# A change to a kernel

A Trainium2 kernel in raw Bass. Each change is traced through the code before it is run; then its result is given, and at the end why.

## The inputs

From the reference program:

~~~python
kernel_name = 'mk_macaron_d1_jaxref_r4_18c11b'
_drawn_inputs = setup_inputs
def setup_inputs(seed: int=0):
    np.random.seed(seed)
    _w = jnp.asarray
    def _L0_attn_setup():
        import jax, jax.numpy as jnp
        import numpy as np
        import math
        E, N, K, R = (256, 16, 4, 64)
        B, L = (2, 512)
        key = jax.random.key(seed)
        ks = jax.random.split(key, 8)
        gn = lambda k, sh, sc: jax.random.normal(k, sh, dtype=jnp.float32) * sc
        W_z = gn(ks[0], (E, E), E ** (-0.5))
        W_params = gn(ks[1], (R + 2 * N, E), E ** (-0.5))
        conv_w = gn(ks[2], (E, 1, K), 0.5)
        dt_std = R ** (-0.5) * 0.1
        W_dt = jax.random.uniform(ks[3], (E, R), jnp.float32, -dt_std, dt_std)
        b_dt = jnp.full((E,), math.log(math.expm1(0.001)), dtype=jnp.float32)
        A_log = jnp.tile(jnp.log(jnp.arange(1, N + 1, dtype=jnp.float32))[None, :], (E, 1))
        D = jnp.ones((E,), dtype=jnp.float32)
        W_out = gn(ks[4], (E, E), E ** (-0.5))
        x = jax.random.normal(ks[5], (B, L, E), dtype=jnp.float32)
        return dict(x=x, W_z=W_z, W_params=W_params, conv_w=conv_w, W_dt=W_dt, b_dt=b_dt, A_log=A_log, D=D, W_out=W_out)
    _L0_attn_in = _L0_attn_setup()
    def _L0_ffn_setup():
        import jax, jax.numpy as jnp
        import numpy as np
        DIM = 256
        HIDDEN = 768
        SCALE = 1.0 / 127.0
        def _dequant(w_int, dtype):
            return w_int.astype(dtype) * jnp.asarray(SCALE, dtype)
        key = jax.random.key(seed)
        k_x, k_g, k_u, k_d = jax.random.split(key, 4)
        x = jax.random.normal(k_x, (4, 512, DIM), dtype=jnp.float32)
        w_gate = jax.random.randint(k_g, (HIDDEN, DIM), -127, 128, dtype=jnp.int32)
        w_up = jax.random.randint(k_u, (HIDDEN, DIM), -127, 128, dtype=jnp.int32)
        w_down = jax.random.randint(k_d, (DIM, HIDDEN), -127, 128, dtype=jnp.int32)
        return {'x': x, 'w_gate': w_gate, 'w_up': w_up, 'w_down': w_down}
    _L0_ffn_in = _L0_ffn_setup()
    _d = {'L0_attn_x': _L0_attn_in['x'], 'L0_attn_W_z': _L0_attn_in['W_z'], 'L0_attn_W_params': _L0_attn_in['W_params'], 'L0_attn_conv_w': _L0_attn_in['conv_w'], 'L0_attn_W_dt': _L0_attn_in['W_dt'], 'L0_attn_b_dt': _L0_attn_in['b_dt'], 'L0_attn_A_log': _L0_attn_in['A_log'], 'L0_attn_D': _L0_attn_in['D'], 'L0_attn_W_out': _L0_attn_in['W_out'], 'L0_ffn_w_gate': _L0_ffn_in['w_gate'], 'L0_ffn_w_up': _L0_ffn_in['w_up'], 'L0_ffn_w_down': _L0_ffn_in['w_down']}
    _x0 = _d['L0_attn_x']
    _d['L0_attn_x'] = jax.random.normal(jax.random.fold_in(jax.random.key(seed), 1), (16, 1024, 256), dtype=_x0.dtype)
    del _x0
    return _d
def setup_inputs(seed=0):
    import zlib
    import numpy as np
    out = dict(_drawn_inputs(seed))
    spreads = {'L0_attn_b_dt': (-6.907255172729492, 0.6), 'L0_attn_D': (1.0, 0.6)}
    factors = {'L0_attn_W_z': 8.0,
     'L0_attn_W_params': 8.0,
     'L0_attn_conv_w': 8.0,
     'L0_attn_W_dt': 8.0,
     'L0_attn_A_log': 8.0,
     'L0_attn_W_out': 8.0}
    for name, (base, spread) in spreads.items():
        noise = np.random.default_rng([zlib.crc32(name.encode()), seed]).standard_normal(out[name].shape)
        drawn = base * np.exp(spread * noise) if base else spread * noise
        out[name] = jnp.asarray(drawn.astype(out[name].dtype))
    for name, factor in factors.items():
        out[name] = (out[name] * factor).astype(out[name].dtype)
    return out
~~~

## The kernel

This version passes the check below. Parts that the changes do not touch are left out, as marked.

~~~python
from contextlib import ExitStack
import numpy as np
import concourse.bass as bass
from concourse import mybir
ALU = mybir.AluOpType
ACT = mybir.ActivationFunctionType
AX_X = mybir.AxisListType.X
F32 = mybir.dt.float32
F32R = mybir.dt.float32r
F16 = mybir.dt.float16
I32 = mybir.dt.int32
P = 128
B, L, E = 16, 1024, 256
HID = 768
N, KW, R = 16, 4, 64
EH = E // P
CH = 512
NC = L // CH
TJ = CH // P
HM = HID // P
AHEAD, DECAYS = 2, 4
TERMS = 2
HIDS = 3
TANHS = 4
BANKS = 6
EPS = 1e-5
A_MIN = 1e-5
XS = 1024.0
Q = 127.0
GATE_HALF = 0.5 / (XS * Q)
H_SCALE = 0.25 / (XS * Q) ** 2
OUT_SCALE = 1.0 / Q
C_ROW, CD_ROW = 64, 96
PROWS = CD_ROW + N
LOOP_FROM, LOOP_TO = 2, 14
AT = {
    "gate": [0.87], "op": [3.88, 3.99, 4.08, 4.42], "ra": [3.44, 4.99, 5.66, 6.46], "dn1": [8.69, 8.72, 15.44, 15.85],
    "rs1": [8.8, 8.9, 16.04, 16.05], "dn2": [22.12, 22.8, 29.25, 31.79], "rs2": [22.88, 23.43, 32.25, 33.28],
    "ln3": [5.25, 9.94], "lr3": [5.75, 9.69], "lx3": [8.74, 12.06], "T3": [9.26, 14.82], "Te3": [9.38, 14.95],
    "Ts3": [11.21, 14.82], "Tl3": [11.26, 15.37], "ln2": [9.7, 16.14], "lr2": [9.64, 15.45], "lx2": [11.19, 17.3],
    "T2": [11.62, 17.93], "Te2": [14.99, 18.7], "ln1": [20.5, 27.62], "lr1": [20.62, 29.25], "lx1": [23.62, 32],
    "T1": [30, 33.76], "Te1": [28.38, 33.37], "Ts1": [30.2, 36.33], "Tl1": [29.38, 42.76], "pm": [18.57, 19.3],
    "pe": [19.2, 19.49], "pl": [20.37], "cv": [19.75, 21.88, 25.25, 26.62], "thcv": [20.44, 22.13, 25.18, 26.25],
    "us": [21.74, 22.69, 26.36, 27.07], "u0": [28.38], "dt": [20.75, 20.12, 24.07, 25.57], "da": [21.5, 20.5, 25.2, 26.07],
    "dl": [22.62, 22.88, 27.57, 27.57], "dp": [22.68, 23.62, 27.64, 28.95], "dt0": [31.18],
    "rm": [26.38, 27.89, 28.38, 30.38], "ai": [29.38, 28.45, 29.75, 34.84], "z": [4.56, 5.69, 4.56, 6.44],
    "thz": [5.68, 5.06, 4.31, 5.68], "zs": [6.56, 6.8, 5.56, 6.68], "gu1": [-2, 7], "gu2": [14, 21], "st": [30, 33.37],
    "ld": [12.51, 14.25], "d": [36.49, 38.99],
    "bc": [-0.1, 0.9, 1.15, 0.9, 1.15, 0.9, 0.9, 0.9, 1.02, 0.9, 0.9, 0.9, 1.52, 0.9, 0.9, 0.9], "cm": [1.4], "ex": [0.02],
}
PACE = {"gu1": 0.9, "gu2": 0.95}
LAGS = {"th": 0.23, "sh": 0.93, "hi": 1.94, "lo": 2.21}
def steps(b):
    ssm, ffn1, ffn2, ln1 = 0 <= b < B, 0 <= b + 1 < B, 0 <= b - 1 < B, 1 <= b + 2 < B
    out = []
    def put(name, i, *ev):
        out.append((AT[name][i], len(out), ev))
    def rows(f, bt):
        for c in range(NC):
            for kind in ("ln", "lr", "lx", "T", "Te") + (("Ts", "Tl") if f != 2 else ()):
                put(f"{kind}{f}", c, kind, f, bt, c)
    def hidden(f, bt):
        for c in range(NC):
            for m in range(HM):
                q = AT[f"gu{f}"][c] + m * PACE[f"gu{f}"]
                for lag, ev in ((0, ("gu",)), (LAGS["th"], ("th", "gu")), (LAGS["sh"], ("sh",)), (LAGS["hi"], ("hi",)),
                                (LAGS["lo"], ("lo",))):
                    out.append((q + lag, len(out), ev + (f, bt, c, m)))
    def down(f, bt):
        for c in range(NC):
            for jp in range(2):
                put(f"dn{f}", 2 * c + jp, "dn", f, bt, c, jp)
                put(f"rs{f}", 2 * c + jp, "rs", f, bt, c, jp)
    if ssm:
        for q in range(2 * N):
            out.append((q, -1, ("scan", b, q // EH, q % EH)))
            out.append((q + AT["cm"][0], len(out), ("cm", b, q // EH, q % EH)))
        for s in range(N):
            out.append((EH * s + AT["bc"][s], len(out), ("bc", b, s)))
        for h in range(EH):
            for c in range(NC):
                put("z", EH * h + c, "z", b, h, c)
                put("thz", EH * h + c, "th", "z", b, h, c)
                put("zs", EH * h + c, "zs", b, h, c)
    for q in range(2 * N):
        row, slot = (b, q + AHEAD) if q + AHEAD < 2 * N else (b + 1, q + AHEAD - 2 * N)
        if 0 <= row < B:
            out.append((q + AT["ex"][0], len(out), ("ex", row, slot // EH, slot % EH)))
    if ffn2:
        put("gate", 0, "gate", b - 1)
        for jp in range(2 * NC):
            put("op", jp, "op", b - 1, jp)
            put("ra", jp, "ra", b - 1, jp)
        rows(3, b - 1)
        hidden(2, b - 1)
        down(2, b - 1)
        for c in range(NC):
            put("st", c, "st", b - 1, c)
    if ffn1:
        hidden(1, b + 1)
        down(1, b + 1)
        rows(2, b + 1)
        for c in range(NC):
            put("pm", c, "pm", b + 1, c)
            put("pe", c, "pe", b + 1, c)
        put("pl", 0, "pl", b + 1)
        for h in range(EH):
            for c in range(NC):
                i = EH * h + c
                put("cv", i, "cv", b + 1, h, c)
                put("thcv", i, "th", "cv", b + 1, h, c)
                put("us", i, "us", b + 1, h, c)
                for kind in ("dt", "da", "dl", "dp", "rm", "ai"):
                    put(kind, i, kind, b + 1, h, c)
            put("d", h, "d", b + 1, h)
        put("u0", 0, "u0", b + 1)
        put("dt0", 0, "dt0", b + 1)
# ... lines 118 to 126 left out
class Counts:
    def __init__(self):
        self.at, self.bank, self.prev, self.total, self.was = {}, {}, {}, {}, {}
        last = {}
        self.slope = {}
        count, jobs, order = {}, 0, {}
        for b in range(-1, B + 1):
            for ev in steps(b):
                kind = ev[0]
                if kind == "T" and ev[1] != 2:
                    self.was[ev] = last.get(("gu", ev[3]))
                elif kind == "hi":
                    self.was[ev] = last.get("dn")
                elif kind == "lx":
                    self.was[ev] = last.get("T")
                if kind in ("lx", "T"):
                    assert last.get("row", "T") != kind, "rows are normalised and transposed in turns"
                    last["row"] = kind
                if kind == "gu":
                    last["gu", ev[3]] = ev + ("up",)
                elif kind == "dn":
                    last["dn"] = ev
                elif kind == "T":
                    last["T"] = ev + (EH - 1,)
                for job in self.jobs(ev):
# ... lines 152 to 163 left out
        one, two = self.total[LOOP_FROM - 1], self.total[LOOP_FROM + 1]
# ... lines 165 to 168 left out
    def jobs(ev):
        kind = ev[0]
        if kind == "gu":
            return [ev + ("gate",), ev + ("up",)]
        if kind == "T":
            return [ev + (h,) for h in range(EH)]
        return [ev] if kind in ("dn", "op", "z", "pm", "cv", "dt", "rm") else []
    @staticmethod
    def increments(ev):
        kind = ev[0]
# ... lines 179 to 181 left out
            return [("xhi", EH)] if ev[1] != 2 else []
        if kind == "cm":
            return [("weighted", 1), ("summed", 1)]
        one = {"bc": "c_spread", "gate": "gated", "pe": "c_high", "u0": "u_first", "dt0": "dt_first", "ai": "acc_begun",
               "d": "du", "da": "sp_exp", "dl": "sp_ln", "dp": "sp_sum", "th": "tanh", "hi": "hi",
               "lo": "lo", "lr": "rstd", "Ts": "lowered", "lx": "normed", "ex": "decay", "scan": "scanned"}
        if kind in one:
            return [(one[kind], {"gate": EH, "da": 2, "dp": 3, "dl": 3, "lr": 4, "Ts": EH}.get(kind, 1))]
        if kind in ("ld", "st"):
            return [(f"{kind}{ev[2]}", 16)]
        return []
def macaron_kernel(nc, x, W_z, W_params, conv_w, W_dt, b_dt, A_log, D, W_out, w_gate, w_up, w_down, out):
    K = Counts()
    with ExitStack() as ctx:
        def sb(name, shape, dt=F32):
            return ctx.enter_context(nc.sbuf_tensor(name, shape, dt))
        def sem(name):
            return ctx.enter_context(nc.semaphore(name))
# ... lines 200 to 212 left out
        hid_hi = sb("hid_hi", [P, HM, CH], F16)
        hid_lo = sb("hid_lo", [P, HM, CH], F16)
        zs = sb("zs", [P, EH, L])
        u = [sb(f"u{i}", [P, EH, 2 + L]) for i in range(2)]
        du = sb("du", [P, EH, L])
        dt = [sb(f"dt{i}", [P, EH, 1 + L]) for i in range(2)]
        params = sb("params", [P, L])
        c_parts = [sb(f"c_parts{i}", [P, L], F32R) for i in range(2)]
        ring = sb("ring", [P, DECAYS + 2 + TERMS, L])
        decay, g, cg = ring[:, 0:DECAYS, :], ring[:, DECAYS:DECAYS + 2, :], ring[:, DECAYS + 2:DECAYS + 2 + TERMS, :]
        acc = [sb(f"acc{i}", [P, EH, L]) for i in range(2)]
# ... lines 224 to 256 left out
        st_p, st_dt = flat[:, o:o + E], flat[:, o + E:o + E + EH * R]
        work = [ctx.enter_context(nc.psum_tensor(f"work{i}", [P, CH], F32)) for i in range(BANKS)]
        c_bank = ctx.enter_context(nc.psum_tensor("c_bank", [P, L], F32))
        ready = [sem(f"bank_ready{i}") for i in range(BANKS)]
        free = [sem(f"bank_free{i}") for i in range(BANKS)]
        S = {s: sem(s) for s in K.slope}
        w_landed, w_set, w_turned, w_kept = sem("w_landed"), sem("w_set"), sem("w_turned"), sem("w_kept")
        s_ident, s_exp, s_set, s_flag, s_fix = sem("s_ident"), sem("s_exp"), sem("s_set"), sem("s_flag"), sem("s_fix")
        def wait(eng, what, step, turn, less=0, apart=False):
            if (what, step) not in K.at:
                return
            s, n = K.at[what, step]
            n -= less
            if what in ("ready", "free"):
                s, slope = (ready if what == "ready" else free)[s], K.bank_slope
            else:
                s, slope = S[s], K.slope[s]
            if turn is not None:
                n = eng.to_reg(turn * slope + n) if apart else turn * slope + n
                if apart:
                    eng.wait_ge(s_set, 1)
            eng.wait_ge(s, n)
        def wait_before(eng, what, step, back, turn):
            before = K.prev[what, step]
            if len(before) >= back:
                wait(eng, what, before[-back], turn)
        def bank(job):
            return work[K.bank[job]]
        def done(job):
            return ready[K.bank[job]]
        def freed(job):
            return free[K.bank[job]]
        def parts(eng, part):
            for b in range(-1, LOOP_FROM):
                part(b, None)
            with eng.Fori(0, (LOOP_TO - LOOP_FROM) // 2) as turn:
                for b in (LOOP_FROM, LOOP_FROM + 1):
                    part(b, turn)
            for b in range(LOOP_TO, B + 1):
                part(b, None)
        def row(b, turn):
            return b if turn is None else turn * 2 + b
# ... lines 299 to 317 left out
            def part(b, turn):
                for ev in steps(b):
                    if ev[0] == "ld":
                        _, bt, c = ev
                        wait(sp, "free", ("dn", 1, bt - 1, c, 1), turn)
                        src = x[row(bt, turn)].rearrange("(c j p) e -> c p j e", c=NC, p=P)[c]
                        sp.dma_start(x_in[:, c * TJ:(c + 1) * TJ, :], src).then_inc(S[f"ld{c}"], 16)
                    elif ev[0] == "st":
                        _, bt, c = ev
                        wait(sp, "free", ("dn", 2, bt, c, 1), turn)
                        dst = out[row(bt, turn)].rearrange("(c j p) e -> c p j e", c=NC, p=P)[c]
                        sp.dma_start(dst, x_fin[:, c * TJ:(c + 1) * TJ, :]).then_inc(S[f"st{c}"], 16)
# ... lines 330 to 333 left out
        def _(pe):
# ... lines 335 to 337 left out
            def turn_group(blocks):
                nonlocal n
                if n >= BANKS:
                    pe.wait_ge(w_kept, n - BANKS + 1)
                for i, src in enumerate(blocks):
                    k, m = src.shape
                    last = pe.transpose(work[n % BANKS][0:m, i * P:i * P + k], src, ident[0:k, 0:k])
                last.then_inc(w_turned, 1)
                n += 1
# ... lines 347 to 362 left out
            def part(b, turn):
                def take(job):
                    s, n = K.at["free", job]
                    if n > 1:
                        n -= 1
                        pe.wait_ge(free[s], n if turn is None else turn * K.bank_slope + n)
                    return bank(job)
                for ev in steps(b):
# ... lines 371 to 401 left out
                    elif kind == "dn":
                        _, f, bt, c, jp = ev
                        wait(pe, "lo", ("lo", f, bt, c, HM - 1), turn)
                        dst = take(ev)
                        for j in range(2):
# ... lines 407 to 411 left out
                        last.then_inc(done(ev), 1)
                    elif kind == "op":
                        _, bt, jp = ev
                        wait(pe, "gated", ("gate", bt), turn)
                        dst = take(ev)
                        for j in range(2):
                            t = (2 * jp + j) * P
# ... lines 419 to 453 left out
                    elif kind == "rm":
                        _, bt, h, c = ev
                        wait(pe, "c_high", ("pe", bt, c), turn)
                        dst = take(ev)
                        pe.matmul(dst[:], inv_a_t[CD_ROW:CD_ROW + N, h * P:(h + 1) * P],
                                  params[CD_ROW:CD_ROW + N, c * CH:(c + 1) * CH],
                                  start=True, stop=True).then_inc(done(ev), 1)
                    elif kind == "bc":
                        _, bt, s = ev
                        wait(pe, "free", ("pm", bt, NC - 1), turn)
                        if s:
                            wait(pe, "weighted", ("cm", bt, s - 1, EH - 1), turn)
                        else:
                            wait(pe, "weighted", ("cm", bt - 1, N - 1, EH - 1), turn)
                        for c in range(NC):
                            last = pe.matmul(c_bank[:, c * CH:(c + 1) * CH], pick[C_ROW:P, s:s + 1].to_broadcast([P - C_ROW, P]),
                                             c_parts[bt % 2][C_ROW:P, c * CH:(c + 1) * CH], start=True, stop=True)
                        last.then_inc(S["c_spread"], 1)
            parts(pe, part)
        @block.scalar
        def _(act):
            act.wait_ge(w_landed, 16 * 11)
            nc.scalar.activation(a_coef[:], a_coef[:], ACT.Exp).then_inc(s_exp, 1)
            act.wait_ge(w_kept, groups)
            act.wait_ge(s_set, 1)
            def part(b, turn):
                for ev in steps(b):
# ... lines 481 to 521 left out
                    elif kind == "hi":
                        _, f, bt, c, m = ev
                        wait(act, "free", ("gu",) + ev[1:] + ("up",), turn)
                        if m == 0:
                            wait(act, "ready", K.was[ev], turn)
                        slot = K.at["hi", ev][1] % HIDS
                        nc.scalar.activation(hid_hi[:, m, :], hid[:, slot, :], ACT.Copy).then_inc(S["hi"], 1)
                    elif kind == "pe":
                        _, bt, c = ev
                        job = ("pm", bt, c)
                        wait(act, "ready", job, turn)
                        wait(act, "ready", ("rm", bt - 1, EH - 1, c), turn)
                        wait(act, "c_spread", ("bc", bt - 2, N - 1), turn)
                        src, t = bank(job), slice(c * CH, (c + 1) * CH)
                        nc.scalar.activation(params[0:R, t], src[0:R, :], ACT.Copy)
                        nc.scalar.activation(params[CD_ROW:CD_ROW + N, t], src[CD_ROW:CD_ROW + N, :], ACT.Copy)
                        nc.scalar.activation(c_parts[bt % 2][C_ROW:C_ROW + N, t], src[C_ROW:C_ROW + N, :], ACT.Copy)
                        nc.scalar.activation(c_parts[bt % 2][CD_ROW:CD_ROW + N, t], src[CD_ROW:CD_ROW + N, :],
                                             ACT.Copy).then_inc(S["c_high"], 1)
                    elif kind == "da":
                        _, bt, h, c = ev
                        job = ("dt",) + ev[1:]
                        wait(act, "ready", job, turn)
                        wait(act, "scanned", ("scan", bt - 2, N - 1, EH - 1), turn)
                        y = dt[bt % 2][:, h, 1 + c * CH:1 + (c + 1) * CH]
# ... lines 547 to 551 left out
                    elif kind == "dl":
                        _, bt, h, c = ev
                        wait(act, "sp_exp", ("da", bt, h, c), turn)
                        wait(act, "sp_sum", ("dp", bt, h - 1, c) if h else ("dp", bt - 1, EH - 1, c), turn)
                        nc.scalar.activation(sp_l[:, c, :], dt[bt % 2][:, h, 1 + c * CH:1 + (c + 1) * CH], ACT.Copy,
                                             bias=1.0).then_inc(S["sp_ln"], 1)
                        wait(act, "sp_ln", ev, turn, less=2)
                        nc.scalar.activation(sp_v[:, c, :], sp_l[:, c, :], ACT.Copy, bias=-1.0).then_inc(S["sp_ln"], 1)
                        wait(act, "sp_ln", ev, turn, less=1)
                        nc.scalar.activation(sp_l[:, c, :], sp_l[:, c, :], ACT.Ln).then_inc(S["sp_ln"], 1)
                    elif kind == "ex":
                        _, bt, s, h = ev
                        if s == 0 and h == 0:
                            wait(act, "dt_first", ("dt0", bt), turn)
                        before = K.prev["decay", ev]
                        if len(before) >= DECAYS:
                            wait(act, "scanned", ("scan",) + before[-DECAYS][1:], turn)
                        slot = K.at["decay", ev][1] % DECAYS
                        nc.scalar.activation(decay[:, slot, :], dt[bt % 2][:, h, 0:L], ACT.Exp,
                                             scale=a_coef[:, h, s:s + 1]).then_inc(S["decay"], 1)
            parts(act, part)
        @block.gpsimd
        def _(pool):
# ... lines 575 to 580 left out
            def part(b, turn):
                for ev in steps(b):
# ... lines 583 to 604 left out
                    elif kind == "dp":
                        _, bt, h, c = ev
                        y = dt[bt % 2][:, h, 1 + c * CH:1 + (c + 1) * CH]
                        wait(pool, "sp_ln", ("dl", bt, h, c), turn)
                        nc.gpsimd.tensor_tensor(sp_l[:, c, :], sp_l[:, c, :], sp_v[:, c, :],
                                                ALU.subtract).then_inc(S["sp_sum"], 1)
                        wait(pool, "sp_sum", ev, turn, less=2)
                        nc.gpsimd.tensor_tensor(y, sp_l[:, c, :], y, ALU.add).then_inc(S["sp_sum"], 1)
                        wait(pool, "sp_sum", ev, turn, less=1)
                        nc.gpsimd.tensor_tensor(y, sp_r[:, c, :], y, ALU.add).then_inc(S["sp_sum"], 1)
                    elif kind == "gate":
                        _, bt = ev
                        for h in range(EH):
                            wait(pool, "summed", ("cm", bt, N - 1, h), turn)
                            if h == 0:
                                wait(pool, "free", ("z", bt, EH - 1, NC - 1), turn)
                            nc.gpsimd.tensor_tensor(acc[bt % 2][:, h, :], acc[bt % 2][:, h, :], zs[:, h, :],
                                                    ALU.mult).then_inc(S["gated"], 1)
                    elif kind == "cm":
                        _, bt, s, h = ev
                        if s == 0 and h == 0:
                            wait(pool, "acc_begun", ("ai", bt, EH - 1, NC - 1), turn)
                        wait(pool, "weighted", ev, turn)
                        wait_before(pool, "summed", ev, 2, turn)
                        slot = K.at["weighted", ev][1] % TERMS
                        nc.gpsimd.tensor_tensor(acc[bt % 2][:, h, :], acc[bt % 2][:, h, :], cg[:, slot, :],
                                                ALU.add).then_inc(S["summed"], 1)
                    elif kind == "d":
                        _, bt, h = ev
                        if h == 0:
                            wait(pool, "u_first", ("u0", bt), turn)
                        wait(pool, "scanned", ("scan", bt - 1, N - 1, h), turn)
                        nc.gpsimd.tensor_tensor(du[:, h, :], u[bt % 2][:, h, 1:1 + L], u[bt % 2][:, h, 0:L],
                                                ALU.subtract).then_inc(S["du"], 1)
            parts(pool, part)
        @block.vector
        def _(dve):
            own = 0
            def then(ins):
                nonlocal own
                own += 1
                ins.then_inc(w_set, 1)
                dve.wait_ge(w_set, own)
# ... lines 648 to 676 left out
            def keep(copies):
                nonlocal n
                dve.wait_ge(w_turned, n + 1)
                for dst, src in copies(work[n % BANKS]):
                    last = nc.vector.tensor_copy(dst, src)
                last.then_inc(w_kept, 1)
                n += 1
# ... lines 684 to 704 left out
            def program(with_tiny):
                def part(b, turn):
                    for ev in steps(b):
# ... lines 708 to 749 left out
                        elif kind == "ra":
                            _, bt, jp = ev
                            job = ("op", bt, jp)
                            t = slice(2 * jp, 2 * jp + 2)
                            wait(dve, f"st{jp // 2}", ("st", bt - 1, jp // 2), turn)
                            wait(dve, "ready", job, turn)
                            nc.vector.tensor_tensor(
                                x_fin[:, t, :].rearrange("p j e -> p (j e)"), bank(job)[:],
                                x_mid[bt % 2][:, t, :].rearrange("p j e -> p (j e)"), ALU.add).then_inc(freed(job), 1)
                        elif kind == "zs":
                            _, bt, h, c = ev
                            job = ("z",) + ev[1:]
                            wait(dve, "tanh", ("th",) + job, turn)
                            wait(dve, "gated", ("gate", bt - 1), turn)
                            nc.vector.scalar_tensor_tensor(zs[:, h, c * CH:(c + 1) * CH], tanh[:, K.at["tanh", ("th",) + job][1] % TANHS, :], 1.0,
                                                           bank(job)[:], ALU.add, ALU.mult).then_inc(freed(job), 1)
                        elif kind == "pl":
                            _, bt = ev
                            for c in range(NC):
                                job = ("pm", bt, c)
                                wait(dve, "c_high", ("pe", bt, c), turn)
                                low = c_parts[bt % 2][CD_ROW:CD_ROW + N, c * CH:(c + 1) * CH]
                                nc.vector.tensor_tensor(low, bank(job)[CD_ROW:CD_ROW + N, :], low.bitcast(F32),
                                                        ALU.subtract).then_inc(freed(job), 1)
                        elif kind == "us":
                            _, bt, h, c = ev
                            job = ("cv",) + ev[1:]
                            wait(dve, "tanh", ("th",) + job, turn)
                            wait(dve, "du", ("d", bt - 2, EH - 1), turn)
                            nc.vector.scalar_tensor_tensor(u[bt % 2][:, h, 2 + c * CH:2 + (c + 1) * CH],
                                                           tanh[:, K.at["tanh", ("th",) + job][1] % TANHS, :], 1.0, bank(job)[:],
                                                           ALU.add, ALU.mult).then_inc(freed(job), 1)
                        elif kind == "u0":
                            _, bt = ev
                            wait(dve, "free", ("cv", bt, EH - 1, 0), turn)
                            nc.vector.tensor_copy(u[bt % 2][:, :, 1:2], u[bt % 2][:, :, 2:3]).then_inc(S["u_first"], 1)
# ... lines 786 to 788 left out
                            nc.vector.tensor_copy(dt[bt % 2][:, :, 0:1], dt[bt % 2][:, :, 1:2]).then_inc(S["dt_first"], 1)
                        elif kind == "ai":
# ... lines 791 to 793 left out
                            wait(dve, "ready", job, turn)
                            wait(dve, "u_first", ("u0", bt), turn)
                            nc.vector.tensor_tensor(t, bank(job)[:], u[bt % 2][:, h, 1 + c * CH:1 + (c + 1) * CH],
                                                    ALU.mult).then_inc(freed(job), 1)
                            wait(dve, "free", job, turn)
                            nc.vector.scalar_tensor_tensor(t, u[bt % 2][:, h, 2 + c * CH:2 + (c + 1) * CH], d_skip[:, h:h + 1], t,
                                                           ALU.mult, ALU.subtract).then_inc(S["acc_begun"], 1)
                        elif kind == "scan":
                            _, bt, s, h = ev
                            i, a = K.at["scanned", ev][1] % 2, K.at["decay", ("ex",) + ev[1:]][1] % DECAYS
                            if s == 0:
                                wait(dve, "du", ("d", bt, h), turn)
                            wait(dve, "decay", ("ex",) + ev[1:], turn)
                            was = K.prev["scanned", ev][-2:]
                            if len(was) == 2:
                                wait(dve, "weighted", ("cm",) + was[0][1:], turn)
                            scan = nc.vector.tensor_tensor_scan(g[:, i, :], du[:, h, :], decay[:, a, :], 0.0, ALU.add, ALU.mult)
                            if not with_tiny:
                                scan.then_inc(S["scanned"], 1)
                                continue
                            _, k = K.at["scanned", ev]
                            at = 4 * (k - 1) if turn is None else turn * (4 * K.slope["scanned"]) + 4 * (k - 1)
                            scan.then_inc(s_fix, 1)
                            before = K.prev["weighted", ("cm",) + ev[1:]][-TERMS:]
                            if len(before) == TERMS:
                                wait(dve, "summed", before[0], turn)
                            v = cg[:, K.at["weighted", ("cm",) + ev[1:]][1] % TERMS, :]
                            nc.vector.scalar_tensor_tensor(v, dt[bt % 2][:, h, 0:L], tiny[:, h, s:s + 1], u[bt % 2][:, h, 1:1 + L],
                                                           ALU.mult, ALU.mult).then_inc(s_fix, 1)
                            dve.wait_ge(s_fix, at + 2)
                            nc.vector.tensor_tensor_scan(v, decay[:, a, :], v, 0.0, ALU.mult, ALU.add).then_inc(s_fix, 1)
                            dve.wait_ge(s_fix, at + 3)
                            nc.vector.tensor_scalar(g[:, i, :], g[:, i, :], kept[:, h, s:s + 1], None, ALU.mult).then_inc(s_fix, 1)
                            dve.wait_ge(s_fix, at + 4)
                            nc.vector.tensor_tensor(g[:, i, :], g[:, i, :], v, ALU.add).then_inc(S["scanned"], 1)
                        elif kind == "cm":
                            _, bt, s, h = ev
                            i, k = K.at["weighted", ev][1] % 2, K.at["weighted", ev][1] % TERMS
                            wait(dve, "scanned", ("scan",) + ev[1:], turn)
                            wait(dve, "c_spread", ("bc", bt, s), turn)
                            was = K.prev["weighted", ev][-TERMS:]
                            if len(was) == TERMS:
                                wait(dve, "summed", was[0], turn)
                            nc.vector.scalar_tensor_tensor(cg[:, k, :], g[:, i, :], inv_a[:, h, s:s + 1], c_bank[:],
                                                           ALU.mult, ALU.mult).then_inc(S["weighted"], 1)
                parts(dve, part)
            with dve.If(n_tiny > 0):
# ... lines 841 to 843 left out
INS = ("L0_attn_x", "L0_attn_W_z", "L0_attn_W_params", "L0_attn_conv_w", "L0_attn_W_dt", "L0_attn_b_dt", "L0_attn_A_log",
       "L0_attn_D", "L0_attn_W_out", "L0_ffn_w_gate", "L0_ffn_w_up", "L0_ffn_w_down")
def kernel(**inputs):
    import concourse.bacc as bacc
    from concourse.bass_utils import run_bass_kernel_spmd
    nc = bacc.Bacc("TRN2", target_bir_lowering=False, num_devices=1, dynamic_dma_scratch_size=1024)
    arrays, args = {}, []
    for name in INS:
        a = np.ascontiguousarray(inputs[name])
        arrays[name] = a
        args.append(nc.dram_tensor(name, a.shape, mybir.dt.from_np(a.dtype), kind="ExternalInput").ap())
    out = nc.dram_tensor("out", (B, L, E), F32, kind="ExternalOutput").ap()
    macaron_kernel(nc, *args, out)
    return run_bass_kernel_spmd(nc, [arrays], core_ids=[0]).results[0]["out"]
~~~

## The check

Each version is built for the chip and then run in the instruction-level simulator with its race detector on. The run must end, and the outputs must be finite and agree with the reference within bounds. A version can fail by a data race, a semaphore race, a deadlock, NaN or inf, wrong values, a read of memory that it has not written, or a refusal by the build. The simulator fills memory that was never written with NaN and refuses most reads of bytes that still belong to an earlier tile.

## Change 1, to the kernel above

~~~diff
--- before.py
+++ after.py
@@ -22,7 +22,7 @@
 TERMS = 2
 HIDS = 3
 TANHS = 4
-BANKS = 6
+BANKS = 4
 EPS = 1e-5
 A_MIN = 1e-5
 XS = 1024.0
@@ -34,63 +34,76 @@
 PROWS = CD_ROW + N
 LOOP_FROM, LOOP_TO = 2, 14
 AT = {
-    "gate": [0.87], "op": [3.88, 3.99, 4.08, 4.42], "ra": [3.44, 4.99, 5.66, 6.46], "dn1": [8.69, 8.72, 15.44, 15.85],
-    "rs1": [8.8, 8.9, 16.04, 16.05], "dn2": [22.12, 22.8, 29.25, 31.79], "rs2": [22.88, 23.43, 32.25, 33.28],
-    "ln3": [5.25, 9.94], "lr3": [5.75, 9.69], "lx3": [8.74, 12.06], "T3": [9.26, 14.82], "Te3": [9.38, 14.95],
-    "Ts3": [11.21, 14.82], "Tl3": [11.26, 15.37], "ln2": [9.7, 16.14], "lr2": [9.64, 15.45], "lx2": [11.19, 17.3],
-    "T2": [11.62, 17.93], "Te2": [14.99, 18.7], "ln1": [20.5, 27.62], "lr1": [20.62, 29.25], "lx1": [23.62, 32],
-    "T1": [30, 33.76], "Te1": [28.38, 33.37], "Ts1": [30.2, 36.33], "Tl1": [29.38, 42.76], "pm": [18.57, 19.3],
-    "pe": [19.2, 19.49], "pl": [20.37], "cv": [19.75, 21.88, 25.25, 26.62], "thcv": [20.44, 22.13, 25.18, 26.25],
-    "us": [21.74, 22.69, 26.36, 27.07], "u0": [28.38], "dt": [20.75, 20.12, 24.07, 25.57], "da": [21.5, 20.5, 25.2, 26.07],
-    "dl": [22.62, 22.88, 27.57, 27.57], "dp": [22.68, 23.62, 27.64, 28.95], "dt0": [31.18],
-    "rm": [26.38, 27.89, 28.38, 30.38], "ai": [29.38, 28.45, 29.75, 34.84], "z": [4.56, 5.69, 4.56, 6.44],
-    "thz": [5.68, 5.06, 4.31, 5.68], "zs": [6.56, 6.8, 5.56, 6.68], "gu1": [-2, 7], "gu2": [14, 21], "st": [30, 33.37],
-    "ld": [12.51, 14.25], "d": [36.49, 38.99],
-    "bc": [-0.1, 0.9, 1.15, 0.9, 1.15, 0.9, 0.9, 0.9, 1.02, 0.9, 0.9, 0.9, 1.52, 0.9, 0.9, 0.9], "cm": [1.4], "ex": [0.02],
+    "scan0": [-2.04, 0.22], "cm": [0.95], "bc": [0.49], "ex": [0.11], "db": [-5.68, 16.09], "gate": [17.97, 0.2],
+    "ld": [9.2, 10.82], "ln1": [22.75, 26.07], "gu1": [-0.73, 7.2], "dn1": [7.38, 7.97, 14.81, 15.1],
+    "ln2": [10.0, 16.23], "pm": [15.67, 18.89], "cv": [19.36, 21.47, 24.12, 25.43],
+    "dt": [19.89, 21.21, 23.62, 25.63], "d": [29.79, 33.22], "u0": [25.46], "dt0": [29.37],
+    "rm": [27.82, 28.3, 28.88, 31.04], "z": [3.03, 3.92, 4.21, 5.75], "op": [2.11, 2.73, 3.59, 5.18],
+    "ln3": [6.96, 10.58], "gu2": [14.0, 21.0], "dn2": [22.15, 22.23, 28.53, 28.83], "st": [28.97, 36.5],
 }
-PACE = {"gu1": 0.9, "gu2": 0.95}
-LAGS = {"th": 0.23, "sh": 0.93, "hi": 1.94, "lo": 2.21}
+PACE = {
+    "gu1": 0.771, "gu2": 1.022,
+}
+LAG = {
+    "th": [0.18], "sh": [0.49], "hi": [1.34], "lo": [1.81], "lr1": [0.6, 0.46], "lx1": [1.54, 2.67],
+    "T1": [3.76, 3.78], "Te1": [3.65, 3.38], "Ts1": [3.82, 4.34], "Tl1": [4.78, 4.18], "lr2": [0.04, 0.5],
+    "lx2": [1.3, 1.06], "T2": [1.61, 1.4], "Te2": [2.48, 1.58], "lr3": [0.27, 0.17], "lx3": [0.69, 1.23],
+    "T3": [2.46, 2.31], "Te3": [2.2, 2.83], "Ts3": [2.62, 3.19], "Tl3": [3.07, 3.53], "rs1": [0.61, 0.27, 0.82, 0.75],
+    "rs2": [0.35, 0.53, 0.64, 1.73], "ra": [0.76, 0.7, 0.89, 0.27], "thz": [0.71, 0.82, 1.37, 0.58],
+    "zs": [0.73, 0.87, 1.78, 1.08], "pe": [0.46, 0.06], "pl": [1.22, 0.49], "thcv": [0.66, 0.34, 0.4, 0.39],
+    "us": [0.62, 0.57, 0.85, 0.6], "da": [0.15, 0.58, 0.52, 0.21], "dl": [1.62, 2.69, 2.09, 1.59],
+    "dp": [2.84, 2.7, 2.52, 2.6], "ai": [0.13, 0.62, 1.13, 0.74],
+}
 def steps(b):
     ssm, ffn1, ffn2, ln1 = 0 <= b < B, 0 <= b + 1 < B, 0 <= b - 1 < B, 1 <= b + 2 < B
     out = []
+    def at(t, *ev):
+        out.append((t, len(out), ev))
     def put(name, i, *ev):
-        out.append((AT[name][i], len(out), ev))
+        at(AT[name][i], *ev)
+    def after(name, lag, i, *ev):
+        at(AT[name][i] + LAG[lag][i], *ev)
     def rows(f, bt):
         for c in range(NC):
-            for kind in ("ln", "lr", "lx", "T", "Te") + (("Ts", "Tl") if f != 2 else ()):
-                put(f"{kind}{f}", c, kind, f, bt, c)
+            put(f"ln{f}", c, "ln", f, bt, c)
+            for kind in ("lr", "lx", "T", "Te") + (("Ts", "Tl") if f != 2 else ()):
+                after(f"ln{f}", f"{kind}{f}", c, kind, f, bt, c)
     def hidden(f, bt):
         for c in range(NC):
             for m in range(HM):
                 q = AT[f"gu{f}"][c] + m * PACE[f"gu{f}"]
-                for lag, ev in ((0, ("gu",)), (LAGS["th"], ("th", "gu")), (LAGS["sh"], ("sh",)), (LAGS["hi"], ("hi",)),
-                                (LAGS["lo"], ("lo",))):
-                    out.append((q + lag, len(out), ev + (f, bt, c, m)))
+                at(q, "gu", f, bt, c, m)
+                at(q + LAG["th"][0], "th", "gu", f, bt, c, m)
+                for kind in ("sh", "hi", "lo"):
+                    at(q + LAG[kind][0], kind, f, bt, c, m)
     def down(f, bt):
         for c in range(NC):
             for jp in range(2):
                 put(f"dn{f}", 2 * c + jp, "dn", f, bt, c, jp)
-                put(f"rs{f}", 2 * c + jp, "rs", f, bt, c, jp)
+                after(f"dn{f}", f"rs{f}", 2 * c + jp, "rs", f, bt, c, jp)
     if ssm:
-        for q in range(2 * N):
-            out.append((q, -1, ("scan", b, q // EH, q % EH)))
-            out.append((q + AT["cm"][0], len(out), ("cm", b, q // EH, q % EH)))
-        for s in range(N):
-            out.append((EH * s + AT["bc"][s], len(out), ("bc", b, s)))
+        for q in range(EH * N):
+            h, s = q // N, q % N
+            out.append((q + (AT["scan0"][h] if s == 0 else 0), -1, ("scan", b, s, h)))
+            at(q + AT["cm"][0], "cm", b, s, h)
+            at(q + AT["bc"][0], "bc", b, s, h)
+        for h in range(EH):
+            put("db", h, "db", b, h)
+        put("gate", 0, "gate", b, 0)
         for h in range(EH):
             for c in range(NC):
                 put("z", EH * h + c, "z", b, h, c)
-                put("thz", EH * h + c, "th", "z", b, h, c)
-                put("zs", EH * h + c, "zs", b, h, c)
-    for q in range(2 * N):
-        row, slot = (b, q + AHEAD) if q + AHEAD < 2 * N else (b + 1, q + AHEAD - 2 * N)
+                after("z", "thz", EH * h + c, "th", "z", b, h, c)
+                after("z", "zs", EH * h + c, "zs", b, h, c)
+    for q in range(EH * N):
+        row, slot = (b, q + AHEAD) if q + AHEAD < EH * N else (b + 1, q + AHEAD - EH * N)
         if 0 <= row < B:
-            out.append((q + AT["ex"][0], len(out), ("ex", row, slot // EH, slot % EH)))
+            at(q + AT["ex"][0], "ex", row, slot % N, slot // N)
     if ffn2:
-        put("gate", 0, "gate", b - 1)
+        put("gate", 1, "gate", b - 1, 1)
         for jp in range(2 * NC):
             put("op", jp, "op", b - 1, jp)
-            put("ra", jp, "ra", b - 1, jp)
+            after("op", "ra", jp, "ra", b - 1, jp)
         rows(3, b - 1)
         hidden(2, b - 1)
         down(2, b - 1)
@@ -102,16 +115,19 @@
         rows(2, b + 1)
         for c in range(NC):
             put("pm", c, "pm", b + 1, c)
-            put("pe", c, "pe", b + 1, c)
-        put("pl", 0, "pl", b + 1)
+            after("pm", "pe", c, "pe", b + 1, c)
+            after("pm", "pl", c, "pl", b + 1, c)
         for h in range(EH):
             for c in range(NC):
                 i = EH * h + c
                 put("cv", i, "cv", b + 1, h, c)
-                put("thcv", i, "th", "cv", b + 1, h, c)
-                put("us", i, "us", b + 1, h, c)
-                for kind in ("dt", "da", "dl", "dp", "rm", "ai"):
-                    put(kind, i, kind, b + 1, h, c)
+                after("cv", "thcv", i, "th", "cv", b + 1, h, c)
+                after("cv", "us", i, "us", b + 1, h, c)
+                put("dt", i, "dt", b + 1, h, c)
+                for kind in ("da", "dl", "dp"):
+                    after("dt", kind, i, kind, b + 1, h, c)
+                put("rm", i, "rm", b + 1, h, c)
+                after("rm", "ai", i, "ai", b + 1, h, c)
             put("d", h, "d", b + 1, h)
         put("u0", 0, "u0", b + 1)
         put("dt0", 0, "dt0", b + 1)
@@ -134,6 +150,7 @@
             for ev in steps(b):
                 kind = ev[0]
                 if kind == "T" and ev[1] != 2:
+                    assert last.get(("gu", ev[3]), (HM - 1,) * 6)[4] == HM - 1
                     self.was[ev] = last.get(("gu", ev[3]))
                 elif kind == "hi":
                     self.was[ev] = last.get("dn")
@@ -143,8 +160,15 @@
                     assert last.get("row", "T") != kind, "rows are normalised and transposed in turns"
                     last["row"] = kind
                 if kind == "gu":
+                    if ev[4] == 0:
+                        assert last.get(("gu", ev[3]), (HM - 1,) * 6)[4] == HM - 1
                     last["gu", ev[3]] = ev + ("up",)
+                elif kind == "hi":
+                    if ev[4] == 0:
+                        assert last.get("chunk") is None or last["dn"][1:] == last["chunk"] + (1,)
+                    last["chunk"] = ev[1:4]
                 elif kind == "dn":
+                    assert ev[4] == 0 or last["dn"][1:] == ev[1:4] + (0,)
                     last["dn"] = ev
                 elif kind == "T":
                     last["T"] = ev + (EH - 1,)
@@ -182,11 +206,11 @@
             return [("xhi", EH)] if ev[1] != 2 else []
         if kind == "cm":
             return [("weighted", 1), ("summed", 1)]
-        one = {"bc": "c_spread", "gate": "gated", "pe": "c_high", "u0": "u_first", "dt0": "dt_first", "ai": "acc_begun",
+        one = {"bc": "c_spread", "gate": "gated", "db": "du_in", "pe": "c_high", "u0": "u_first", "dt0": "dt_first", "ai": "acc_begun",
                "d": "du", "da": "sp_exp", "dl": "sp_ln", "dp": "sp_sum", "th": "tanh", "hi": "hi",
                "lo": "lo", "lr": "rstd", "Ts": "lowered", "lx": "normed", "ex": "decay", "scan": "scanned"}
         if kind in one:
-            return [(one[kind], {"gate": EH, "da": 2, "dp": 3, "dl": 3, "lr": 4, "Ts": EH}.get(kind, 1))]
+            return [(one[kind], {"da": 2, "dp": 3, "dl": 3, "lr": 4, "Ts": EH}.get(kind, 1))]
         if kind in ("ld", "st"):
             return [(f"{kind}{ev[2]}", 16)]
         return []
@@ -257,6 +281,7 @@
         st_p, st_dt = flat[:, o:o + E], flat[:, o + E:o + E + EH * R]
         work = [ctx.enter_context(nc.psum_tensor(f"work{i}", [P, CH], F32)) for i in range(BANKS)]
         c_bank = ctx.enter_context(nc.psum_tensor("c_bank", [P, L], F32))
+        du_bank = ctx.enter_context(nc.psum_tensor("du_bank", [P, L], F32))
         ready = [sem(f"bank_ready{i}") for i in range(BANKS)]
         free = [sem(f"bank_free{i}") for i in range(BANKS)]
         S = {s: sem(s) for s in K.slope}
@@ -412,7 +437,7 @@
                         last.then_inc(done(ev), 1)
                     elif kind == "op":
                         _, bt, jp = ev
-                        wait(pe, "gated", ("gate", bt), turn)
+                        wait(pe, "gated", ("gate", bt, EH - 1), turn)
                         dst = take(ev)
                         for j in range(2):
                             t = (2 * jp + j) * P
@@ -459,10 +484,12 @@
                                   params[CD_ROW:CD_ROW + N, c * CH:(c + 1) * CH],
                                   start=True, stop=True).then_inc(done(ev), 1)
                     elif kind == "bc":
-                        _, bt, s = ev
+                        _, bt, s, h = ev
                         wait(pe, "free", ("pm", bt, NC - 1), turn)
                         if s:
-                            wait(pe, "weighted", ("cm", bt, s - 1, EH - 1), turn)
+                            wait(pe, "weighted", ("cm", bt, s - 1, h), turn)
+                        elif h:
+                            wait(pe, "weighted", ("cm", bt, N - 1, h - 1), turn)
                         else:
                             wait(pe, "weighted", ("cm", bt - 1, N - 1, EH - 1), turn)
                         for c in range(NC):
@@ -531,7 +558,7 @@
                         job = ("pm", bt, c)
                         wait(act, "ready", job, turn)
                         wait(act, "ready", ("rm", bt - 1, EH - 1, c), turn)
-                        wait(act, "c_spread", ("bc", bt - 2, N - 1), turn)
+                        wait(act, "c_spread", ("bc", bt - 2, N - 1, EH - 1), turn)
                         src, t = bank(job), slice(c * CH, (c + 1) * CH)
                         nc.scalar.activation(params[0:R, t], src[0:R, :], ACT.Copy)
                         nc.scalar.activation(params[CD_ROW:CD_ROW + N, t], src[CD_ROW:CD_ROW + N, :], ACT.Copy)
@@ -559,6 +586,11 @@
                         nc.scalar.activation(sp_v[:, c, :], sp_l[:, c, :], ACT.Copy, bias=-1.0).then_inc(S["sp_ln"], 1)
                         wait(act, "sp_ln", ev, turn, less=1)
                         nc.scalar.activation(sp_l[:, c, :], sp_l[:, c, :], ACT.Ln).then_inc(S["sp_ln"], 1)
+                    elif kind == "db":
+                        _, bt, h = ev
+                        wait(act, "du", ("d", bt, h), turn)
+                        wait(act, "scanned", ("scan", bt, N - 1, h - 1) if h else ("scan", bt - 1, N - 1, EH - 1), turn)
+                        nc.scalar.activation(du_bank[:], du[:, h, :], ACT.Copy).then_inc(S["du_in"], 1)
                     elif kind == "ex":
                         _, bt, s, h = ev
                         if s == 0 and h == 0:
@@ -613,19 +645,18 @@
                         wait(pool, "sp_sum", ev, turn, less=1)
                         nc.gpsimd.tensor_tensor(y, sp_r[:, c, :], y, ALU.add).then_inc(S["sp_sum"], 1)
                     elif kind == "gate":
-                        _, bt = ev
-                        for h in range(EH):
-                            wait(pool, "summed", ("cm", bt, N - 1, h), turn)
-                            if h == 0:
-                                wait(pool, "free", ("z", bt, EH - 1, NC - 1), turn)
-                            nc.gpsimd.tensor_tensor(acc[bt % 2][:, h, :], acc[bt % 2][:, h, :], zs[:, h, :],
-                                                    ALU.mult).then_inc(S["gated"], 1)
+                        _, bt, h = ev
+                        wait(pool, "summed", ("cm", bt, N - 1, h), turn)
+                        for c in range(NC):
+                            wait(pool, "free", ("z", bt, h, c), turn)
+                        nc.gpsimd.tensor_tensor(acc[bt % 2][:, h, :], acc[bt % 2][:, h, :], zs[:, h, :],
+                                                ALU.mult).then_inc(S["gated"], 1)
                     elif kind == "cm":
                         _, bt, s, h = ev
-                        if s == 0 and h == 0:
-                            wait(pool, "acc_begun", ("ai", bt, EH - 1, NC - 1), turn)
+                        if s == 0:
+                            wait(pool, "acc_begun", ("ai", bt, h, NC - 1), turn)
                         wait(pool, "weighted", ev, turn)
-                        wait_before(pool, "summed", ev, 2, turn)
+                        wait_before(pool, "summed", ev, 1, turn)
                         slot = K.at["weighted", ev][1] % TERMS
                         nc.gpsimd.tensor_tensor(acc[bt % 2][:, h, :], acc[bt % 2][:, h, :], cg[:, slot, :],
                                                 ALU.add).then_inc(S["summed"], 1)
@@ -633,7 +664,7 @@
                         _, bt, h = ev
                         if h == 0:
                             wait(pool, "u_first", ("u0", bt), turn)
-                        wait(pool, "scanned", ("scan", bt - 1, N - 1, h), turn)
+                        wait(pool, "du_in", ("db", bt - 1, h), turn)
                         nc.gpsimd.tensor_tensor(du[:, h, :], u[bt % 2][:, h, 1:1 + L], u[bt % 2][:, h, 0:L],
                                                 ALU.subtract).then_inc(S["du"], 1)
             parts(pool, part)
@@ -760,17 +791,16 @@
                             _, bt, h, c = ev
                             job = ("z",) + ev[1:]
                             wait(dve, "tanh", ("th",) + job, turn)
-                            wait(dve, "gated", ("gate", bt - 1), turn)
+                            wait(dve, "gated", ("gate", bt - 1, h), turn)
                             nc.vector.scalar_tensor_tensor(zs[:, h, c * CH:(c + 1) * CH], tanh[:, K.at["tanh", ("th",) + job][1] % TANHS, :], 1.0,
                                                            bank(job)[:], ALU.add, ALU.mult).then_inc(freed(job), 1)
                         elif kind == "pl":
-                            _, bt = ev
-                            for c in range(NC):
-                                job = ("pm", bt, c)
-                                wait(dve, "c_high", ("pe", bt, c), turn)
-                                low = c_parts[bt % 2][CD_ROW:CD_ROW + N, c * CH:(c + 1) * CH]
-                                nc.vector.tensor_tensor(low, bank(job)[CD_ROW:CD_ROW + N, :], low.bitcast(F32),
-                                                        ALU.subtract).then_inc(freed(job), 1)
+                            _, bt, c = ev
+                            job = ("pm", bt, c)
+                            wait(dve, "c_high", ("pe", bt, c), turn)
+                            low = c_parts[bt % 2][CD_ROW:CD_ROW + N, c * CH:(c + 1) * CH]
+                            nc.vector.tensor_tensor(low, bank(job)[CD_ROW:CD_ROW + N, :], low.bitcast(F32),
+                                                    ALU.subtract).then_inc(freed(job), 1)
                         elif kind == "us":
                             _, bt, h, c = ev
                             job = ("cv",) + ev[1:]
@@ -802,12 +832,12 @@
                             _, bt, s, h = ev
                             i, a = K.at["scanned", ev][1] % 2, K.at["decay", ("ex",) + ev[1:]][1] % DECAYS
                             if s == 0:
-                                wait(dve, "du", ("d", bt, h), turn)
+                                wait(dve, "du_in", ("db", bt, h), turn)
                             wait(dve, "decay", ("ex",) + ev[1:], turn)
                             was = K.prev["scanned", ev][-2:]
                             if len(was) == 2:
                                 wait(dve, "weighted", ("cm",) + was[0][1:], turn)
-                            scan = nc.vector.tensor_tensor_scan(g[:, i, :], du[:, h, :], decay[:, a, :], 0.0, ALU.add, ALU.mult)
+                            scan = nc.vector.tensor_tensor_scan(g[:, i, :], du_bank[:], decay[:, a, :], 0.0, ALU.add, ALU.mult)
                             if not with_tiny:
                                 scan.then_inc(S["scanned"], 1)
                                 continue
@@ -830,7 +860,7 @@
                             _, bt, s, h = ev
                             i, k = K.at["weighted", ev][1] % 2, K.at["weighted", ev][1] % TERMS
                             wait(dve, "scanned", ("scan",) + ev[1:], turn)
-                            wait(dve, "c_spread", ("bc", bt, s), turn)
+                            wait(dve, "c_spread", ("bc", bt, s, h), turn)
                             was = K.prev["weighted", ev][-TERMS:]
                             if len(was) == TERMS:
                                 wait(dve, "summed", was[0], turn)
~~~

### Trace

1. Hunks in order.
 - `BANKS` goes 6 to 4. Every `AT` time but gu2's is new, and the evacuation times become `LAG` offsets.
 - `steps` walks h-major (`h, s = q // N, q % N`). `bc` becomes per (s, h), `gate` per h, `pl` per c, and a `db` event is new.
 - `Counts` gains asserts on gu, hi, dn and T order.
 - Semaphore `du_in` is new, and `gated` counts one per gate event.
 - `du_bank` [128, 1024] F32 is new in PSUM.
 - Waits change in `op`, `bc`, `pe`, `gate`, `cm`, `d`, `zs`, `pl` and `scan`; `db` is a ScalarE copy; the scan reads `du_bank`.

2. Space. Each work tile is 512 fp32, one 2 KiB bank. `c_bank` and `du_bank` are 4 KiB, two banks each: 4 + 2 + 2 = 8. Semaphores lose four bank ones and gain one. SBUF does not grow.

3. Operands. `tensor_tensor_scan(g, du_bank, decay, ...)` has one PSUM input and one SBUF input. The Trainium skill's PSUM page allows VectorE one PSUM tensor input. `db` writes fp32 to PSUM from ScalarE, a 4-byte dtype. Both are legal.

4. `du_bank` ordering. For row b, `db(b,0)` at -5.68 waits for `d(b,0)` (29.79 in step b-1) and `scan(b-1,15,1)` (q=31). `db(b,1)` at 16.09 waits for `scan(b,15,0)` (q=15). The scans at -2.04 and 16.22 wait for `du_in`. Write and read alternate, so no bank collision. At row 0 the missing predecessor means no wait, rightly.

5. `du` reuse. `d(bt,h)` now waits for `db(bt-1,h)`, the only remaining reader of `du`; the tiny path reads dt, u and decay, not du. But the removed wait on `scanned(bt-1,15,h)` also ordered other things. Question: who orders `us` before `d(bt,1)`?

6. `us` times are 19.98, 22.04, 24.97, 26.03; `u0` is at 25.46. So `us(bt,1,1)` is now issued after `u0`, where it used to come before (27.07 against 28.38). `u_first` no longer covers u[:,1,514:1026]. `d(bt,1)` is at 33.22. For bt>=1 GpSimd has already passed `cm` at q=31 (31.95), waiting for `weighted` from a VectorE instruction behind `us`. VectorE is strict FIFO and the kernel's grouped increments (`pe`) rest on the same kind of cover. Ordered.

7. Row 0 (step -1) has no `cm`. `ln1` of row 1 runs there: `ln1` c=1 is at 26.07, after 26.03, then lr 26.53, lx 28.74, T 29.85, Ts 30.41, Tl 30.25. The old times put `lr2` before `ln2` (9.64, 9.70), so lr and ln sit on different engines. If GpSimd carries lr, lx or Tl, its wait reaches a VectorE instruction behind `us`. The GpSimd branches are among the left-out lines (part), so this is likely but not shown.

8. `ai(bt,1,1)` at 31.78 reads the same half of u on VectorE, and the Trainium skill's Vector page says DRAIN does not make a same-engine read-after-write safe. It waits for `ready` of rm(1,1). After cv(1,1) at 25.43 PE issues dt, T, T, rm, rm, rm, dn, dn, T, T, rm in the full steps (no dn2 in step -1). With four banks taken in turn, cv(1,1)'s bank is reused by the fourth, rm(0,0), whose `take` waits for the `free` that `us(1,1)` raises. The later `ready` then covers it. Bank choice is in left-out lines (__init__); nine reuses over four banks make the cover very likely. `ai(1,0)` reads only columns that `us(1,0)` wrote before `u0`.

9. `c_bank`. `bc(b,s,h)` at q+0.49 waits for the preceding cm (q-0.05): s-1 same h, (15, h-1) at s=0,h=1, or the prior row's (15,1). `cm` waits for its own `c_spread`. `c_parts` reuse waits for `bc(bt-2,15,1)`, the last. `pl` c=1 (19.38) follows c=0 (16.89) on one engine, so waiting for pm c=1 covers both.

10. `acc` and gate. `cm(b,s,h)` now directly follows another addition to the same acc half; `wait_before(..., 1)` waits for the immediately preceding `summed`, closing the GpSimd read-after-write. s==0 waits for `ai(bt,h,1)`, which for that h follows c=0. Gate h=0 at 17.97 follows summed of q=15 (15.95) and z of h=0 (zs 3.76, 4.79). Gate h=1 at 0.2 of the next step follows q=31 and precedes op at 2.11. zs(h) waits for the previous row's gate of that h. `gated` rises in the order (b-1,1), (b,0) on one engine.

11. g and decay rings. Scan q waits for cm q-2 (at q-1.05), earlier than q. Scan(b,0,0) at -2.04 needs q=30 of the prior row. `ex` runs two ahead over four slots and waits for the scan four back. 32 events per row keep slots constant.

12. Asserts. hi chunks start at 0.61, 8.54, 15.34, 22.34; dn pairs end at 7.97, 15.1, 22.23, 28.83, each between the right chunks. Last lo times 4.94, 12.87, 20.92, 27.92 precede dn at 7.38, 14.81, 22.15, 28.53. lx/T run 7.65/9.42, 11.30/11.61, 11.81/12.89, 17.29/17.63, 24.29/26.51, 28.74/29.85: strictly in turns. gu chunks end at 3.13, 11.06, 19.11, 26.11, before T at 9.42, 12.89, 26.51, 29.85.

13. Deadlock with four banks. Tight places: gu at 3.125 needs gu of 2.35, freed 2.84; op 3.59 needs op 2.73, freed 3.43; z 3.92 needs z 3.03, freed 3.76; gu 17.07 needs dn 15.1 (15.85) and pm (16.89); T 29.85 needs rm (28.92) and dn (29.17); rm 31.04 needs dn (30.56). Each evacuation is earlier in the global order. Jobs per row: 48+12+8+4+4+2+4+4+4 = 90, two rows 180, a multiple of 4, so the loop's bank mapping repeats.

14. Producers. ln2 c=0 at 10.0 follows rs1 (7.99, 8.24), c=1 at 16.23 follows 15.63, 15.85. pm 15.67 and 18.89 follow Te2 12.48 and 17.81. dp ends at 28.23, dt0 29.37, ex of the new row 30.11; dt0's own wait is left out, but its order after dp is unchanged.

15. Weighing. No printed line yields a certain fault; values are the same arithmetic in another order. The riskiest access is `d(0,1)` reading u written by `us(0,1,1)` after `u0`; later rows are closed by the `weighted` wait in GpSimd's `cm`, row 0 probably by the ln1 chain. A pass is expected, with a data race as the residual risk.

Verdict before the run: it passes the check (chance of passing: 77 in 100).

### Result

The version passed the check. It also gave the right result on a Trainium2 chip.

## Why change 1 passed

A near version failed with a data race:

~~~text
RaceCondition: Single-core race (core 0)
WRITE(hid_hi) without proper synchronization with prior op READ(hid_hi) which is PE instruction #136, but this WRITE is only synchronized with PE instructions through #131.
Prior Instruction I-364 :  PE Matmult wait:S[bank_free0]>=5 out=[dt.float32@work0_set:[[512, 128], [1, 256]]] in=[dt.float16@wd_t_set:[[1536, 128], [1, 256]], dt.float16@hid_hi_set:[[3072, 128], [1, 128]]] start_tensor_calc=True stop_tensor_calc=False tile_size=(128, 128) tile_position=(0, 0) 
[cut]
~~~

From that version to this one (the hunks that bear on the fault; 2 others are left out):

~~~diff
--- before.py
+++ after.py
@@ -35,21 +35,23 @@
 LOOP_FROM, LOOP_TO = 2, 14
 AT = {
-    "scan0": [0.4, 0.4], "cm": [1.4], "bc": [0.6], "ex": [0.02], "db": [-0.9, 15.1], "gate": [17.5, 0.87],
-    "ld": [12.5, 14.25], "ln1": [20.5, 27.6], "gu1": [-2.0, 7.0], "dn1": [8.7, 9.0, 15.4, 15.7],
-    "ln2": [9.7, 16.1], "pm": [18.6, 19.3], "cv": [19.75, 21.9, 25.25, 26.6], "dt": [20.1, 20.75, 24.0, 25.5],
-    "d": [30.0, 31.0], "u0": [27.4], "dt0": [31.2], "rm": [27.5, 28.2, 28.9, 30.4], "z": [4.5, 5.0, 5.5, 6.4],
-    "op": [3.9, 4.2, 4.5, 4.8], "ln3": [5.5, 12.3], "gu2": [14.0, 21.0], "dn2": [22.1, 22.8, 29.2, 30.0],
-    "st": [30.0, 33.4],
+    "scan0": [-2.04, 0.22], "cm": [0.95], "bc": [0.49], "ex": [0.11], "db": [-5.68, 16.09], "gate": [17.97, 0.2],
+    "ld": [9.2, 10.82], "ln1": [22.75, 26.07], "gu1": [-0.73, 7.2], "dn1": [7.38, 7.97, 14.81, 15.1],
+    "ln2": [10.0, 16.23], "pm": [15.67, 18.89], "cv": [19.36, 21.47, 24.12, 25.43],
+    "dt": [19.89, 21.21, 23.62, 25.63], "d": [29.79, 33.22], "u0": [25.46], "dt0": [29.37],
+    "rm": [27.82, 28.3, 28.88, 31.04], "z": [3.03, 3.92, 4.21, 5.75], "op": [2.11, 2.73, 3.59, 5.18],
+    "ln3": [6.96, 10.58], "gu2": [14.0, 21.0], "dn2": [22.15, 22.23, 28.53, 28.83], "st": [28.97, 36.5],
 }
-PACE = {"gu1": 0.9, "gu2": 0.95}
+PACE = {
+    "gu1": 0.771, "gu2": 1.022,
+}
 LAG = {
-    "th": [0.23], "sh": [0.6], "hi": [1.2], "lo": [1.5],
-    "lr1": [0.4, 0.4], "lx1": [2.0, 2.0], "T1": [3.0, 3.0], "Te1": [3.2, 3.2], "Ts1": [3.3, 3.3], "Tl1": [3.4, 3.4],
-    "lr2": [0.4, 0.4], "lx2": [1.2, 1.2], "T2": [1.8, 1.8], "Te2": [2.0, 2.0],
-    "lr3": [0.4, 0.4], "lx3": [1.6, 1.6], "T3": [2.2, 2.2], "Te3": [2.4, 2.4], "Ts3": [2.5, 2.5], "Tl3": [2.6, 2.6],
-    "rs1": [0.3, 0.3, 0.3, 0.3], "rs2": [0.3, 0.3, 0.3, 0.3], "ra": [0.3, 0.3, 0.3, 0.3],
-    "thz": [0.23, 0.23, 0.23, 0.23], "zs": [0.6, 0.6, 0.6, 0.6], "pe": [0.3, 0.3], "pl": [0.6, 0.6],
-    "thcv": [0.23, 0.23, 0.23, 0.23], "us": [0.6, 0.6, 0.6, 0.6],
-    "da": [0.5, 0.5, 0.5, 0.5], "dl": [2.0, 2.0, 2.0, 2.0], "dp": [2.5, 2.5, 2.5, 2.5], "ai": [0.6, 0.6, 0.6, 0.6],
+    "th": [0.18], "sh": [0.49], "hi": [1.34], "lo": [1.81], "lr1": [0.6, 0.46], "lx1": [1.54, 2.67],
+    "T1": [3.76, 3.78], "Te1": [3.65, 3.38], "Ts1": [3.82, 4.34], "Tl1": [4.78, 4.18], "lr2": [0.04, 0.5],
+    "lx2": [1.3, 1.06], "T2": [1.61, 1.4], "Te2": [2.48, 1.58], "lr3": [0.27, 0.17], "lx3": [0.69, 1.23],
+    "T3": [2.46, 2.31], "Te3": [2.2, 2.83], "Ts3": [2.62, 3.19], "Tl3": [3.07, 3.53], "rs1": [0.61, 0.27, 0.82, 0.75],
+    "rs2": [0.35, 0.53, 0.64, 1.73], "ra": [0.76, 0.7, 0.89, 0.27], "thz": [0.71, 0.82, 1.37, 0.58],
+    "zs": [0.73, 0.87, 1.78, 1.08], "pe": [0.46, 0.06], "pl": [1.22, 0.49], "thcv": [0.66, 0.34, 0.4, 0.39],
+    "us": [0.62, 0.57, 0.85, 0.6], "da": [0.15, 0.58, 0.52, 0.21], "dl": [1.62, 2.69, 2.09, 1.59],
+    "dp": [2.84, 2.7, 2.52, 2.6], "ai": [0.13, 0.62, 1.13, 0.74],
 }
 def steps(b):
@@ -158,6 +161,13 @@
                     last["row"] = kind
                 if kind == "gu":
+                    if ev[4] == 0:
+                        assert last.get(("gu", ev[3]), (HM - 1,) * 6)[4] == HM - 1
                     last["gu", ev[3]] = ev + ("up",)
+                elif kind == "hi":
+                    if ev[4] == 0:
+                        assert last.get("chunk") is None or last["dn"][1:] == last["chunk"] + (1,)
+                    last["chunk"] = ev[1:4]
                 elif kind == "dn":
+                    assert ev[4] == 0 or last["dn"][1:] == ev[1:4] + (0,)
                     last["dn"] = ev
                 elif kind == "T":
~~~

`hid_hi` has one [P, HM, CH] buffer for all chunks. Its reuse is guarded only at `if m == 0`, by a ScalarE wait on `K.was[ev]`, and `self.was[ev] = last.get("dn")` records whichever `dn` precedes that `hi` in the event order. The times in `AT` and `LAG` therefore decide whether the guard names the right matmul. That rule comes from the code.

In the near version `hi` of gu1's second chunk is at 7.0 + 1.2 = 8.2, ahead of dn1 at 8.7 and 9.0. In the first step no `dn` exists yet, so `wait` returns at once. gu2's first `hi`, at 15.2, also precedes dn1 at 15.4 and 15.7, and its second, at 22.2, precedes the dn2 at 22.8.

The message shows a PE matmul reading `hid_hi`, #136, while the write is ordered only through #131. The pair is likely the first chunk's `dn` and the second chunk's `hi`.

Here the chunk-starting `hi` events are at 0.61, 8.54, 15.34 and 22.34. The last three follow dn pairs ending at 7.97, 15.1 and 22.23; the first follows the previous step's last `dn`, 28.83 where that step has gu2 and 15.1 where it has not. The new assert on `last["dn"][1:] == last["chunk"] + (1,)` makes the build check this. The kernel before the change kept the order by time alone: 8.94 after 8.72, 15.94 after 15.85, 22.94 after 22.8.

The trace in hindsight. The forecast was right. Step 12 decided it: its `hi`, `dn` and `lo` times recount correctly and close the `hid_hi` reuse, though step 15 ranked `u` as the riskiest access.

Step 8 is false for full steps in "dt, T, T, rm, rm, rm, dn, dn, T, T, rm". gu2's last pair at 26.11 comes after dt, and dn at 28.53 and 28.83 precede rm at 28.88. The order is dt, gate, up, T, T, rm, rm, dn, dn, rm, T, T, rm. The fourth job after cv(1,1) is then the first T job. It is rm(0,0) in steps -1 and 0, which have no gu2 or dn2, and in step 14, where the `ln1` flag is false. Step 8 also says that `ai(1,0)` reads only columns that `us(1,0)` wrote; it reads column 1 too, which `u0` writes, and its `u_first` wait covers that.

Steps 7 and 8 leaned on left-out GpSimd and bank lines. The pass means the checker found no race on `u` there; it does not show which wait orders it.

To carry over. When event times are retuned in a kernel whose waits are recorded from the last event in list order, recompute for each single-buffered chunk that its first overwrite (`hi`) sorts after the last reader (`dn`) of the chunk before, the first step included.
